# A change to a kernel

A Trainium2 kernel in raw Bass. Each change is traced through the code before it is run; then its result is given, and at the end why.

## The inputs

From the reference program:

~~~python
kernel_name = 'mk_gps_d1_gnn_r16_cf8a9a'
~~~

The reference program's inputs, by name, type and shape:

~~~text
x: float32 [6250, 256]
src: int32 [100000]
dst: int32 [100000]
L0_gnn_W1: float32 [256, 256]
L0_gnn_b1: float32 [256]
L0_gnn_W2: float32 [256, 256]
L0_gnn_b2: float32 [256]
L0_mix_Wq: float32 [256, 256]
L0_mix_Wkv: float32 [512, 256]
L0_mix_Wproj: float32 [256, 256]
L0_mix_bproj: float32 [256]
L0_ffn_Wr: float32 [256, 8]
L0_ffn_br: float32 [8]
L0_ffn_ln_g: float32 [8, 256]
L0_ffn_ln_b: float32 [8, 256]
L0_ffn_W1: float32 [8, 256, 1024]
L0_ffn_b1: float32 [8, 1024]
L0_ffn_W2: float32 [8, 1024, 256]
L0_ffn_b2: float32 [8, 256]
~~~

## The kernel

This version passes the check below. Parts that the changes do not touch are left out, as marked.

~~~python
import concourse.bass as bass
from concourse import mybir
from contextlib import ExitStack
F32 = mybir.dt.float32
F32R = mybir.dt.float32r
I32 = mybir.dt.int32
BF16 = mybir.dt.bfloat16
ALU = mybir.AluOpType
ACT = mybir.ActivationFunctionType
AX = mybir.AxisListType
DVE_ENGINE, PE_ENGINE = mybir.EngineType.DVE, mybir.EngineType.PE
P = 128
N, D, E = 6250, 256, 100000
NT = -(-N // P)
TAIL = N - (NT - 1) * P
ET = -(-E // P)
EPAD = ET * P - E
PAD_DST = 1 << 14
SPI = 17
STEPS = NT * SPI
assert STEPS >= ET + NT - 1
DX = D + 4
MID = NT * P // 2
BLOCKS = NT + STEPS - (ET + NT - 1)
PAIRS = BLOCKS // 2
assert BLOCKS % 2 == 0 and PAIRS % 2 == 0
SG = -(-STEPS // P)
# ... lines 28 to 32 left out
assert all((t * ROWS_INV) >> 16 == t // ROWS for t in range(ET))
# ... lines 34 to 49 left out
SP_P, SP_W = 125, 800
assert SP_P * SP_W == E
XCH = 7
XIN = NT // XCH
assert NT % XCH == 0
# ... lines 55 to 58 left out
def gps_layer(nc, x, src, dst, wqkv, wproj, bproj, gw1, gb1, gw2, gb2, wr, br, wide, vectors, out):
    whole = ExitStack()
    sems = {}
    def sem(name):
        if name not in sems:
            sems[name] = nc.alloc_semaphore(name=name)
        return sems[name]
# ... lines 66 to 71 left out
    def dram(name, shape, dt):
        return nc.dram_tensor(name, shape, dt, kind="Internal").ap()
    def sb(ctx, name, shape, dt=F32):
        return ctx.enter_context(nc.sbuf_tensor(name, shape, dt))
# ... lines 76 to 79 left out
    def link(eng, s, ins):
        tallies[s] = tallies.get(s, 0) + 1
        ins.then_inc(sem(s), 1)
        eng.wait_ge(sem(s), tallies[s])
# ... lines 84 to 90 stand in the diff
    w_lo = dram("w_lo", [P, NT * SPLIT], F32)
    e_dst_rows = e_dst.rearrange("(t p) o -> t (p o)", p=P)
    e_src_rows = e_src.rearrange("(t p) o -> t (p o)", p=P)
    def by_turn(eng, body):
# ... lines 95 to 100 left out
    with whole, nc.allow_non_contiguous_dma("a few columns of one word"):
        node = sb(whole, "node", [P, BLOCKS, D])
        ident = sb(whole, "ident", [P, P])
        ones = sb(whole, "ones", [P, P])
        dis = sb(whole, "dis", [P, BLOCKS])
# ... lines 106 to 113 left out
        slot_row = sb(whole, "slot_row", [P, SC], I32)
        slot_sum = sb(whole, "slot_sum", [P, SC], I32)
        slot_pick = sb(whole, "slot_pick", [P, SC, 2])
        which_i = sb(whole, "which_i", [1, FT], I32)
        acc_ctx = ExitStack()
        acc = sb(acc_ctx, "acc", [P, BLOCKS * D])
        accv = acc[:, :].rearrange("p (t d) -> p t d", d=D)
# ... lines 121 to 124 left out
        srcs = sb(steps_ctx, "srcs", [P, ET], I32)
        words = sb(steps_ctx, "words", [1, SG * P], I32)
# ... lines 127 to 133 left out
        assert GP * 4 >= ET + NT - 1
        pre_ctx = ExitStack()
        first = sb(pre_ctx, "first", [P, SG], I32)
        tile_no = sb(pre_ctx, "tile_no", [P, SG])
        s_no = sb(pre_ctx, "s_no", [P, SG])
        iota_s = sb(pre_ctx, "iota_s", [P, SG * P])
        s_no2 = sb(pre_ctx, "s_no2", [P, 2, 4])
# ... lines 141 to 146 stand in the diff
            eng.dma_start(first[1:P, 0:1], edges[P:P * P].rearrange("(p w) -> p w", w=P)[:, 0:1]).then_inc(sem(name), 16)
            eng.dma_start(first[:, 1:SG - 1, None], mid[:, :, 0:1]).then_inc(sem(name), 16)
            eng.dma_start(first[0:ET - 1 - (SG - 1) * P, SG - 1:SG],
                          edges[(SG - 1) * P * P:end].rearrange("(p w) -> p w", w=P)[:, 0:1]).then_inc(sem(name), 16)
            eng.dma_start(first[ET - 1 - (SG - 1) * P:ET - (SG - 1) * P, SG - 1:SG],
                          edges[end:end + 1].rearrange("(p w) -> p w", w=1)).then_inc(sem(name), 16)
# ... lines 153 to 159 stand in the diff
            scan = sb(ph, "scan", [SP_P, SP_W])
            onesr = sb(ph, "onesr", [SP_P, SP_W])
            rank = sb(ph, "rank", [SP_P, SP_W])
            rank_i = sb(ph, "rank_i", [SP_P, SP_W], I32)
            tri = sb(ph, "tri", [P, P])
            bcur = sb(ph, "bcur", [SP_P, 1])
            base = sb(ph, "base", [SP_P, 1])
            shift = sb(ph, "shift", [SP_P, 1])
            viol = sb(ph, "viol", [SP_P, 1])
            flag = sb(ph, "flag", [1, 1], I32)
            padd = sb(ph, "padd", [1, EPAD], I32)
            pads = sb(ph, "pads", [1, EPAD], I32)
            ps = banks(ph, 2)
            with nc.Block() as block:
                @block.sync
                def _(sp):
                    sp.dma_start(d_pm[:, 0:SP_W], dst.rearrange("(p w) -> p w", w=SP_W)).then_inc(sem("dpm"), 16)
                    sp.wait_ge(sem("edge_mem"), 4)
                    with nc.allow_non_contiguous_dma("one word per row of edges"):
                        sp.dma_start(d_pm[0:SP_P - 1, SP_W:SP_W + 1],
                                     dst.rearrange("(p w) -> p w", w=SP_W)[1:SP_P, 0:1]).then_inc(sem("dpm_next"), 16)
                        first_of_tiles(sp, dst, "first")
                    sp.dma_start(e_dst[0:E, :].rearrange("(a b) o -> a (b o)", a=32),
                                 dst.rearrange("(a b) -> a b", a=32)).then_inc(sem("copy_d"), 16)
                    sp.dma_start(e_dst[E:ET * P, :].rearrange("n o -> o n"), padd[:, :]).then_inc(sem("copy_d"), 16)
                    sp.dma_start(e_src[0:E, :].rearrange("(a b) o -> a (b o)", a=32),
# ... lines 186 to 192 stand in the diff
                    pool.memset(ident[:, :], 0.0).then_inc(sem("consts"), 1)
                    pool.memset(onesr[:, :], 1.0).then_inc(sem("consts"), 1)
                    pool.memset(valid[:, :], 1.0).then_inc(sem("consts"), 1)
# ... lines 196 to 209 left out
                    pool.affine_select(out=tile_no[:, :], in_=tile_no[:, :], compare_op=ALU.is_gt, fill=float(PAD_DST), base=ET,
# ... lines 211 to 226 left out
                    with pool.If(unordered > 0):
                        for s, n in (("copy_d", 32), ("copy_s", 32), ("spm", 16), ("first", 64)):
                            pool.wait_ge(sem(s), n)
                        pool.wait_ge(sem("ranked"), 1)
                        with pool.Fori(0, SP_W) as j:
                            pool.tensor_copy(b_i[:, 0:1], rank_i[:, bass.ds(j, 1)]).then_inc(sem("ord_col"), 1)
                            pool.tensor_copy(b_i[:, 1:2], d_pm[:, bass.ds(j, 1)]).then_inc(sem("ord_col"), 1)
                            pool.tensor_copy(b_i[:, 2:3], s_pm[:, bass.ds(j, 1)]).then_inc(sem("ord_col"), 1)
                            pool.wait_ge(sem("ord_col"), j * 3 + 3)
                            pool.nop(nofuse=True)
                            pool.indirect_dma_start(e_dst, bass.IndirectOffsetOnAxis(ap=b_i[:, 0:1], axis=0),
                                                    b_i[:, 1:2], None).then_inc(sem("ord_dma"), 16)
                            pool.indirect_dma_start(e_src, bass.IndirectOffsetOnAxis(ap=b_i[:, 0:1], axis=0),
# ... lines 240 to 246 left out
                def _(v):
                    v.memset(padd[:, :], PAD_DST).then_inc(sem("edge_mem"), 1)
                    v.memset(pads[:, :], 0).then_inc(sem("edge_mem"), 1)
                    v.memset(d_pm[:, SP_W:SP_W + 1], PAD_DST).then_inc(sem("edge_mem"), 1)
                    v.memset(first[:, :], 0).then_inc(sem("edge_mem"), 1)
                    v.memset(zero[:, :], 0.0).then_inc(sem("zeroed"), 1)
                    v.memset(dis[:, NT:BLOCKS], 0.0)
                    v.memset(node[:, NT - 1:BLOCKS, :], 0.0).then_inc(sem("tail0"), 1)
                    v.wait_ge(sem("dpm"), 16)
                    v.wait_ge(sem("dpm_next"), 16)
                    link(v, "ord", v.tensor_scalar(b_i[:, :], d_pm[:, :], 7, None, ALU.arith_shift_right))
                    link(v, "ord", v.tensor_tensor(mask[:, :], b_i[:, 0:SP_W], b_i[:, 1:SP_W + 1], ALU.is_gt))
# ... lines 259 to 263 left out
                    with v.If(unordered > 0):
                        link(v, "ord2", v.tensor_scalar(b_f[:, :], b_i[:, :], float(NT - 1), None, ALU.min))
# ... lines 266 to 270 left out
                        with v.Fori(0, NT) as b:
                            n = b * per + done
                            v.tensor_scalar(mask[:, :], b_f[:, 0:SP_W], bcur[:, :], None, ALU.is_equal).then_inc(sem("ord2"), 1)
                            v.wait_ge(sem("ord2"), n + 1)
                            v.tensor_tensor_scan(scan[:, :], onesr[:, :], mask[:, :], 0.0, ALU.mult, ALU.add).then_inc(sem("ord2"), 1)
                            v.wait_ge(sem("ord2"), n + 2)
                            v.tensor_copy(viol[:, :], scan[:, SP_W - 1:SP_W]).then_inc(sem("ord_tot"), 1)
                            v.wait_ge(sem("ord_sum"), b + 1)
                            v.tensor_tensor(shift[:, :], ps[0][0:SP_P, 0:1], base[:, :], ALU.add).then_inc(sem("ord2"), 1)
                            v.wait_ge(sem("ord2"), n + 3)
                            v.scalar_tensor_tensor(scan[:, :], scan[:, :], shift[:, :], mask[:, :], ALU.add, ALU.mult).then_inc(sem("ord2"), 1)
                            v.wait_ge(sem("ord2"), n + 4)
                            v.tensor_tensor(rank[:, :], rank[:, :], scan[:, :], ALU.add).then_inc(sem("ord2"), 1)
                            v.tensor_tensor(base[:, :], base[:, :], ps[1][0:SP_P, 0:1], ALU.add).then_inc(sem("ord2"), 1)
# ... lines 285 to 288 left out
                def _(t):
                    t.wait_ge(sem("consts"), 15)
                    t.wait_ge(sem("viol"), 1)
                    t.matmul(ps[0][0:1, 0:1], viol[:, :], ones[0:SP_P, 0:1], start=True, stop=True).then_inc(sem("viol_sum"), 1)
                    t.wait_ge(sem("flag"), 1)
                    unordered = t.value_load(flag[0:1, 0:1], min_val=0, max_val=1)
                    with t.If(unordered > 0):
                        with t.Fori(0, NT) as b:
                            t.wait_ge(sem("ord_tot"), b + 1)
                            t.matmul(ps[0][0:SP_P, 0:1], tri[0:SP_P, 0:SP_P], viol[:, :], start=True, stop=True)
                            t.matmul(ps[1][0:SP_P, 0:1], ones[0:SP_P, 0:SP_P], viol[:, :], start=True, stop=True).then_inc(sem("ord_sum"), 1)
# ... lines 300 to 302 left out
        with ExitStack() as ph:
            ctx_name[0] = "prep"
            tb_i = sb(ph, "tb_i", [P, SG], I32)
            tb = sb(ph, "tb", [P, SG])
            before = sb(ph, "before", [P, SG, SG * P], BF16)
            t_i = sb(ph, "t_i", [P, SG], I32)
            b_s = sb(ph, "b_s", [P, SG])
            b_128 = sb(ph, "b_128", [P, SG])
            word_i = sb(ph, "word_i", [P, SG], I32)
            turn_i = sb(ph, "turn_i", [P, SG], I32)
            word_f = sb(ph, "word_f", [P, SG])
# ... lines 314 to 319 stand in the diff
            hi_b = sb(ph, "hi_b", [P, STEPS - 1], BF16)
            hi_hot = sb(ph, "hi_hot", [P, HI, STEPS - 1], BF16)
            lo_flat = acc[:, :].bitcast(BF16)
            lo_hot = lo_flat.rearrange("p (l s) -> p l s", l=LO)
# ... lines 324 to 345 left out
            with nc.Block() as block:
                @block.sync
                def _(sp):
                    full = ET // P * P
                    sp.wait_ge(sem("copy_s"), 32)
                    sp.dma_start(rows_i[:, 1, 0:SG - 1, :], e_src_rows[0:full, :].rearrange("(g p) w -> p g w", p=P)
                                 ).then_inc(sem("rows_s"), 16)
                    sp.dma_start(rows_i[0:ET - full, 1, SG - 1, :], e_src_rows[full:ET, :]).then_inc(sem("rows_s"), 16)
# ... lines 354 to 360 left out
                    for i, (w, b) in enumerate(((gw1, gb1), (gw2, gb2))):
# ... lines 362 to 365 left out
                        sp.dma_start(w_r[:, :, :], wr.rearrange("(c p) n -> p c n", p=P)).then_inc(sem("weights"), 16)
                        sp.dma_start(b_r[:, :], br[None, :].to_broadcast([P, NX])).then_inc(sem("weights"), 16)
                    sp.wait_ge(sem("words"), 16)
                    sp.wait_ge(sem("weights"), 9 * 16)
# ... lines 370 to 378 stand in the diff
                    for g in range(SG):
                        pool.wait_ge(sem("t_i"), g + 1)
                        at = bass.IndirectOffsetOnAxis(ap=t_i[:, g:g + 1], axis=0)
                        pool.indirect_dma_start(rows_i[:, 0, g, :], None, e_dst_rows, at).then_inc(sem("rows_d"), 16)
                    pool.wait_ge(sem("counted"), 2)
                    pool.memset(acc[:, NT * D:BLOCKS * D], 0.0).then_inc(sem("acc_tail"), 1)
                @block.vector
                def _(v):
                    v.wait_ge(sem("first"), 64)
                    v.wait_ge(sem("prep_c"), 4)
                    link(v, "prp", v.tensor_scalar(tb_i[:, :], first[:, :], 7, None, ALU.arith_shift_right))
                    link(v, "prp", v.scalar_tensor_tensor(tb[:, :], tb_i[:, :], float(NT - 1), tile_no[:, :], ALU.min, ALU.add))
# ... lines 391 to 393 left out
                                        ALU.is_ge).then_inc(sem("before"), 1)
# ... lines 395 to 404 left out
                    link(v, "prp", v.tensor_scalar(turn_i[:, :], t_i[:, :], float(ROWS_INV), None, ALU.mult))
                    link(v, "prp", v.tensor_scalar(turn_i[:, :], turn_i[:, :], 16, None, ALU.arith_shift_right))
                    link(v, "prp", v.scalar_tensor_tensor(word_f[:, :], turn_i[:, :], -float(ROWS), t_i[:, :], ALU.mult, ALU.add))
                    link(v, "prp", v.scalar_tensor_tensor(word_f[:, :], t_i[:, :], float(LOW), word_f[:, :], ALU.mult, ALU.add))
                    v.tensor_scalar(word_i[:, :], word_f[:, :], float(LOW), None, ALU.add).then_inc(sem("word_i"), 1)
                    link(v, "prp", v.tensor_scalar(b_128[:, :], b_s[:, :], float(P), None, ALU.mult))
                    v.wait_ge(sem("tiles2"), 1)
                    for c, n in enumerate(CNT_P):
                        v.scalar_tensor_tensor(b_s2[0:n, c, :], s_no2[0:n, c, :], 1.0, ps_tiles2[0:n, 4 * c:4 * c + 4],
                                               ALU.add, ALU.subtract).then_inc(sem("b_s2"), 1)
                    for c, n in enumerate(CNT_P):
# ... lines 416 to 418 left out
                    def means(lo, hi):
                        for c in range(lo, hi):
                            v.wait_ge(sem(f"x_in{c}"), 16)
                            if c == XIN - 1:
# ... lines 423 to 429 stand in the diff
                                        ALU.subtract, ALU.min).then_inc(sem("rows_b"), 1)
                    for j, (lo, hi) in enumerate(((0, 4 * P), (4 * P, STEPS - 1))):
                        v.wait_ge(sem("rows_t"), j + 1)
                        v.tensor_copy(z_i[:, lo:hi], ps_dst[:, lo:hi]).then_inc(sem("z_i"), 1)
                    v.wait_ge(sem("z_i"), 2)
                    v.tensor_scalar(hi_i[:, :], z_i[:, :], 5, None, ALU.arith_shift_right).then_inc(sem("hi_i"), 1)
                    v.wait_ge(sem("hi_i"), 1)
                    v.scalar_tensor_tensor(lo_b[:, :], hi_i[:, :], -float(LO), z_i[:, :], ALU.mult, ALU.add
                                           ).then_inc(sem("lo_b"), 1)
                    v.wait_ge(sem("hi_b"), 1)
                    for h in range(HI):
                        v.tensor_scalar(hi_hot[:, h, :], hi_b[:, :], float(h), None, ALU.is_equal).then_inc(sem("hots"), 1)
# ... lines 442 to 448 stand in the diff
                    v.tensor_tensor(sq[:, :], stat[:, :, 2], stat[:, :, 5], ALU.add).then_inc(sem("sq"), 1)
                    v.wait_ge(sem("gap"), 1)
                    v.scalar_tensor_tensor(gap[:, :], gap[:, :], float(D) / 4.0, gap[:, :], ALU.mult, ALU.mult).then_inc(sem("gap"), 1)
# ... lines 452 to 454 left out
                    v.tensor_scalar(rstd0[:, :], sq[:, :], 1.0 / D, LN_EPS, ALU.mult, ALU.add).then_inc(sem("var"), 1)
# ... lines 456 to 460 left out
                    v.scalar_tensor_tensor(nmr0[:, :], mean2[:, :], -0.5, rstd0[:, :], ALU.mult, ALU.mult).then_inc(sem("nmr"), 1)
# ... lines 462 to 468 left out
                    v.tensor_tensor(by_x[:, :], rstd0[:, :], dis[:, 0:NT], ALU.mult).then_inc(sem("by"), 1)
                    v.tensor_tensor(by_1[:, :], nmr0[:, :], dis[:, 0:NT], ALU.mult).then_inc(sem("by"), 1)
                    v.wait_ge(sem("by"), 2)
                    for c in range(XIN):
                        for k in SCALE_V:
                            i = c * XCH + k
                            v.tensor_scalar(accv[:, i, :], node[:, i, :], by_x[:, i:i + 1], by_1[:, i:i + 1], ALU.mult, ALU.add
                                            ).then_inc(sem("scaled_v"), 1)
                @block.tensor
                def _(t):
                    for s in range(SG):
                        t.wait_ge(sem("before"), s + 1)
# ... lines 481 to 484 left out
                    for c, n in enumerate(CNT_P):
# ... lines 486 to 498 left out
                    t.wait_ge(sem("rows_f"), 2)
                    for g in range(SG):
                        n = min(P, ET - g * P)
                        ins = t.transpose(ps_src[:, g * P:g * P + n], rows_f[0:n, g, :], ident[0:n, 0:n])
# ... lines 503 to 513 left out
                    for c, n in enumerate(CNT_P):
# ... lines 515 to 521 left out
                    for c, n in enumerate(CNT_P):
                        t.wait_ge(sem("cnt_t"), c + 1)
                        for g in range(4):
                            ins = t.matmul(ps_deg, cnt_t[0:n, c, g, :], bind[0:n, c, g, :],
                                           start=(c == 0 and g == 0), stop=(c == 1 and g == 3))
# ... lines 527 to 532 stand in the diff
                                    x[c * XCH * P:(c * XCH + n) * P, :].rearrange("(t p) d -> p t d", p=P)
                                    ).then_inc(sem(f"x_in{c}"), 16)
                    a.wait_ge(sem("tail0"), 1)
                    a.dma_start(node[0:TAIL, NT - 1, :], x[(NT - 1) * P:N, :]).then_inc(sem("x_last"), 16)
                    for j, (lo, hi) in enumerate(ROW_COLS):
                        a.wait_ge(sem("z_i"), j + 1)
# ... lines 539 to 548 stand in the diff
                    a.wait_ge(sem("var"), 1)
                    a.activation(rstd0[:, :], rstd0[:, :], ACT.Sqrt).then_inc(sem("std"), 1)
                    count_out(a, 0, 64, P, lambda to, of: a.activation(to, of, ACT.Copy))
                    count_out(a, 1, 160, GP, lambda to, of: a.activation(to, of, ACT.Copy))
                    a.wait_ge(sem("cnt_tp"), 2)
                    a.wait_ge(sem("cnt_t"), 1)
                    a.activation(cnt_t[0:GP - P, 1, :, :].rearrange("p g d -> p (g d)"), ps_tp[1][0:GP - P, :], ACT.Copy
# ... lines 556 to 559 left out
                    for c in range(XIN):
                        for k in SCALE_A:
                            i = c * XCH + k
                            a.activation(accv[:, i, :], node[:, i, :], ACT.Identity, scale=by_x[:, i:i + 1], bias=by_1[:, i:i + 1]
                                         ).then_inc(sem("scaled_a"), 1)
        pre_ctx.close()
        retire("zeroed")
        def gathers(pool, layer, rows):
            for n in range(ET):
                if n >= ROWS:
                    pool.wait_ge(sem(f"summed{layer}"), n - ROWS + NT)
                pool.indirect_dma_start(rows[:, n % ROWS, :], None, table[layer],
                                        bass.IndirectOffsetOnAxis(ap=srcs[:, n:n + 1], axis=0)
                                        ).then_inc(sem(f"slot_{n % ROWS}"), 16)
        def tiles_here(sp, layer):
            for n in range(ET):
                sp.wait_ge(sem(f"slot_{n % ROWS}"), (n // ROWS + 1 + layer * -(-(ET - n % ROWS) // ROWS)) * 16)
# ... lines 577 to 582 left out
        def block_of(s):
            _, regs = nc.values_load_multi_w_load_instructions(words[0:1, s:s + 1], engines=(DVE_ENGINE,), min_val=LOW, max_val=ET * LOW + LOW - 1,
                                                               skip_runtime_bounds_check_because="the count in a word is 1 to ET")
            return ((s + 1 - (regs[0] >> 6)) * D).with_bounds(min_val=0, max_val=(BLOCKS - 1) * D)
        def tile_of(t, s):
            word = t.value_load(words[0:1, s:s + 1], min_val=LOW, max_val=ET * LOW + LOW - 1)
            return ((word & (LOW - 1)) * D).with_bounds(min_val=0, max_val=(ROWS - 1) * D), word >> 6
        def step_add(v, layer, s, block):
# ... lines 591 to 593 left out
            to = acc[:, bass.ds(block, D)]
            v.tensor_tensor(to, to, step_ps[s % PSB][:, 0:D], ALU.add).then_inc(sem(f"added{layer}"), 1)
        def step_sum(t, layer, s, slot, here):
# ... lines 597 to 600 left out
            t.matmul(step_ps[s % PSB][:, 0:D], sel[:, s % SELS, :], rows_flat[:, bass.ds(slot, D)], start=True, stop=True
# ... lines 602 to 624 left out
        def tile(buf, t):
            return dense(buf[:, bass.ds(t, 1), :])
        with ExitStack() as ph:
# ... lines 628 to 638 left out
            with nc.Block() as block:
# ... lines 640 to 646 left out
                def _(a):
                    def one(i, is_first):
                        if not is_first:
                            a.wait_ge(sem("m_xt_ps"), i)
                        a.activation(xc[:, :], tile(node, i), ACT.Identity, scale=rstd0[:, bass.ds(i, 1)],
                                     bias=nmr0[:, bass.ds(i, 1)]).then_inc(sem("m_xc"), 1)
                        a.wait_ge(sem("m_xt_ps"), i + 1)
                        a.activation(xt[:, :, :].rearrange("p c n -> p (c n)"), ps_t[:, 0:KC * P], ACT.Copy
# ... lines 655 to 661 left out
                        a.activation(vv[:, :], ps_v[:, 0:D], ACT.Copy).then_inc(sem("m_v"), 1)
# ... lines 663 to 665 left out
                def _(v):
# ... lines 667 to 681 left out
                    for c in range(KC):
                        v.tensor_tensor(ctx_q[:, c, 0:P].rearrange("p (h d) -> p h d", d=HD),
                                        ps_c[:, c * P:(c + 1) * P].rearrange("p (h d) -> p h d", d=HD),
                                        hmask[:, c, 4 * c:4 * c + 4, None].to_broadcast([P, 4, HD]), ALU.mult
                                        ).then_inc(sem("ctx"), 1)
                        v.tensor_scalar(ks_h[:, c, :], hmask[:, c, :], ps_k[:, c:c + 1], None, ALU.mult
                                        ).then_inc(sem("ctx"), 1)
                @block.tensor
                def _(t):
# ... lines 691 to 693 left out
                    def between(i, k):
# ... lines 695 to 712 left out
                        if k == 13:
                            t.wait_ge(sem("m_k"), i + 1)
                            t.wait_ge(sem("m_v"), i + 1)
                            for c in range(KC):
                                t.matmul(ps_c[:, c * P:(c + 1) * P], vv[:, c * P:(c + 1) * P], qk[:, c * P:(c + 1) * P],
                                         start=False, stop=False, skip_group_check=True)
                                ins = t.matmul(ps_k[:, c:c + 1], qk[:, c * P:(c + 1) * P], valid[:, bass.ds(i, 1)],
# ... lines 720 to 726 left out
        def slots(eng, body, lag=LAG):
            def peeled(n):
                body(n, n % 2, lambda d: 0 <= n - d < PAIRS)
            for n in range(4):
                peeled(n)
            with eng.Fori(2, PAIRS // 2 - 1) as turn_no:
                for q in range(2):
                    body(turn_no * 2 + q, q, lambda d: True)
            for n in range(PAIRS - 2, PAIRS + lag):
                peeled(n)
        def later(eng, name, count, n, d):
            if not isinstance(n, int) or n - d >= 0:
                eng.wait_ge(sem(name), count)
        def pair(buf, n):
            return buf[:, bass.ds(n * 2, 2), :]
        def flat2(ap):
            return ap.rearrange("p h d -> p (h d)")
        def conv_scalar(a, layer, more=None, lag=LAG):
            def scale(n, q):
                later(a, f"c_t{layer}", n - 1, n, 2)
                for h in range(2):
                    a.activation(sc[q][:, h, :], tile(accv, n * 2 + h), ACT.Copy, scale=dis[:, bass.ds(n * 2 + h, 1)]
                                 ).then_inc(sem(f"c_sc{layer}"), 1)
            def body(n, q, has):
                if has(-1):
                    scale(n + 1, 1 - q)
                if has(0):
                    a.wait_ge(sem(f"c_t{layer}"), n + 1)
                    later(a, f"c_m{layer}", n - 1, n, 2)
                    a.activation(aggt[q][:, :], ps_t[q][:, :], ACT.Copy).then_inc(sem(f"c_at{layer}"), 1)
                if has(2):
# ... lines 758 to 760 left out
                if more:
                    more(n, q, has)
            scale(0, 0)
            slots(a, body, lag)
        def conv_tensor(t, layer, more=None, lag=LAG):
            def body(n, q, has):
                if has(0):
# ... lines 768 to 772 left out
                if has(1):
# ... lines 774 to 781 left out
                if more:
                    more(n, q, has)
            slots(t, body, lag)
        def conv_vector(v, layer, n, q, has):
            if has(1):
# ... lines 787 to 792 left out
            if has(2):
# ... lines 794 to 802 left out
        with ExitStack() as ph:
            ctx_name[0] = "c0"
            work = sb(ph, "work0", [P, 10, 2 * D])
            sc, aggt, zz, ez, hh = conv_views(work)
            bk = banks(ph, 5)
            ps_t, ps_z, ps_m = bk[0:2], bk[2:4], bk[4]
            with nc.Block() as block:
# ... lines 810 to 821 stand in the diff
                        if has(2):
                            pool.wait_ge(sem("c_h0"), n - 1)
                            pool.tensor_tensor(pair(accv, n - 2), hh[q][:, :].rearrange("p (h d) -> p h d", h=2),
                                               dis[:, bass.ds((n - 2) * 2, 2), None].to_broadcast([P, 2, D]), ALU.mult
                                               ).then_inc(sem("c_u0"), 1)
# ... lines 827 to 835 left out
                def _(a):
                    a.wait_ge(sem("ctx_w"), 1)
                    a.activation(ctx_q[:, :, :].rearrange("p c o -> p (c o)"), ps_m[:, :], ACT.Copy).then_inc(sem("ctx_s"), 1)
                    conv_scalar(a, 0)
                @block.vector
                def _(v):
                    slots(v, lambda n, q, has: conv_vector(v, 0, n, q, has))
        with ExitStack() as ph:
# ... lines 844 to 858 left out
            with nc.Block() as block:
# ... lines 860 to 866 left out
                def _(a):
# ... lines 868 to 878 left out
                    def one(i, is_first):
                        if not is_first:
                            a.wait_ge(sem("a_t"), i)
                        a.activation(qc[:, :], tile(node, i), ACT.Copy).then_inc(sem("a_qc"), 1)
# ... lines 883 to 888 left out
                        a.activation(qt[:, :, :].rearrange("p c n -> p (c n)"), ps_t[:, 0:KC * P], ACT.Copy
# ... lines 890 to 893 left out
                        a.activation(whi[:, :], wraw[:, :], ACT.Copy).then_inc(sem("w_hi"), 1)
                        a.wait_ge(sem("a_t2"), i + 1)
                        a.activation(qdt[:, :, :].rearrange("p c n -> p (c n)"), ps_t2[:, 0:KC * P], ACT.Copy
# ... lines 897 to 900 left out
                        a.activation(mixb[:, :], ps_o[:, 0:D], ACT.Copy).then_inc(sem("a_mix"), 1)
# ... lines 902 to 908 left out
                def _(v):
                    def between(i, k):
# ... lines 911 to 914 left out
                        if k == 5:
# ... lines 916 to 922 left out
                            v.tensor_tensor(qd[:, :].rearrange("p (h d) -> p h d", d=HD),
                                            tile(node, i).rearrange("p (h d) -> p h d", d=HD),
                                            den[:, :, None].to_broadcast([P, HEADS, HD]), ALU.mult
# ... lines 926 to 974 left out
        with ExitStack() as ph:
# ... lines 976 to 981 left out
            n_hi = 2 * XCH * SC
            hi_hot = [flat_work[:, q * n_hi:(q + 1) * n_hi].rearrange("p (u s) -> p u s", s=SC) for q in range(2)]
            lo_hot = [sb(ph, f"lo_hot{q}", [P, 2, XCH, P], F32R) for q in range(2)]
            hi_id = [sb(ph, f"hi_id{q}", [P, 2, XCH, SC], F32R) for q in range(2)]
            pos_i, hi_i, lo_i = (sb(ph, n, [P, 2, NT], I32) for n in ("pos_i", "hi_i", "lo_i"))
            hi_c = sb(ph, "hi_c", [P, XIN, 2 * XCH])
            lo_c = sb(ph, "lo_c", [P, XIN, 2 * XCH])
# ... lines 989 to 996 left out
            stat = sb(ph, "statf", [P, BLOCKS, 6])
# ... lines 998 to 1013 left out
            n_i = sb(ph, "n_i", [P, NX], I32)
# ... lines 1015 to 1021 left out
            with nc.Block() as block:
                @block.sync
                def _(sp):
                    for c in range(XIN):
                        n = XCH - (c == XIN - 1)
                        sp.wait_ge(sem("c_u1"), -(-(c + 1) * XCH // 2))
                        sp.dma_start(sums[1 + c * XCH * P:1 + (c * XCH + n) * P, :].rearrange("(t p) d -> p t d", p=P),
                                     node[:, c * XCH:c * XCH + n, :]).then_inc(sem("f_sums"), 16)
                    sp.dma_start(sums[1 + (NT - 1) * P:1 + N, :], node[0:TAIL, NT - 1, :]).then_inc(sem("f_sums"), 16)
                    sp.wait_ge(sem("c_u1"), PAIRS)
                    sp.dma_start(sums[1 + N:1 + N + TS, :].rearrange("(t p) d -> p t d", p=P),
                                 node[:, BLOCKS - 2:BLOCKS, :]).then_inc(sem("f_sums"), 16)
                    sp.dma_start(rows_x[0:1, :], acc[0:1, (BLOCKS - 2) * D:(BLOCKS - 2) * D + DX]).then_inc(sem("f_rows"), 16)
                    sp.wait_ge(sem("f_w"), 3)
                    for c in range(XIN):
                        sp.wait_ge(sem("f_xn2"), (c + 1) * XCH)
                        sp.dma_start(rows_x[1 + c * XCH * P:1 + (c + 1) * XCH * P, :].rearrange("(t p) d -> p t d", p=P),
                                     xnv[:, c * XCH:(c + 1) * XCH, :]).then_inc(sem("f_rows"), 16)
                    sp.wait_ge(sem("f_sums"), (XIN + 2) * 16)
                    sp.wait_ge(sem("f_rows"), (XIN + 1) * 16)
                @block.gpsimd
                def _(pool):
# ... lines 1044 to 1064 left out
                    def body(n, q, has):
                        if has(2):
# ... lines 1067 to 1069 left out
                            pool.tensor_tensor(xs[q][:, :, :], pair(node, n - 2),
# ... lines 1071 to 1074 left out
                            pool.tensor_tensor(pair(node, n - 2), pair(node, n - 2),
# ... lines 1076 to 1079 left out
                def _(a):
                    def copies(n, q, has):
                        if has(3):
                            a.wait_ge(sem("f_t"), n - 2)
                            later(a, "f_l", n - 4, n, 5)
                            a.activation(xst[1 - q][:, :], ps_xt[1 - q][:, :], ACT.Copy).then_inc(sem("f_at"), 1)
# ... lines 1086 to 1093 left out
                    a.wait_ge(sem("c_u1"), PAIRS)
                    a.wait_ge(sem("f_rows"), 16)
                    with a.Fori(0, XIN) as c:
                        for k in range(XCH):
                            i = c * XCH + k
                            a.activation(dense(xnv[:, bass.ds(i, 1), 0:D]), tile(node, i), ACT.Identity, scale=both[:, bass.ds(i, 1)],
                                         bias=nmr[:, bass.ds(i, 1)]).then_inc(sem("f_xn2"), 1)
                    a.wait_ge(sem("f_ids"), 1)
                    for c in range(XIN):
# ... lines 1103 to 1105 left out
                        for k in range(XCH):
                            i = c * XCH + k
                            a.activation(hi_id[c % 2][:, :, k, :],
                                         hi_hot[c % 2][:, k::XCH, :], ACT.Copy, scale=ids[:, i:i + 1]
                                         ).then_inc(sem("f_hid"), 1)
                @block.tensor
                def _(t):
                    for c in range(KC):
                        ins = t.matmul(ps_l[:, BLOCKS * NX:(BLOCKS + 1) * NX], ones[:, :], w_r[:, c, :],
                                       start=(c == 0), stop=(c == KC - 1))
                    ins.then_inc(sem("f_ws"), 1)
                    def router(n, q, has):
                        if has(3):
# ... lines 1119 to 1124 left out
                        if has(4):
                            t.wait_ge(sem("f_at"), n - 3)
                            for h in range(2):
                                for c in range(KC):
                                    j = h * KC + c
                                    ins = t.matmul(ps_l[:, bass.ds((n * 2 - 8 + h) * NX, NX)], xst[q][:, j * P:(j + 1) * P],
# ... lines 1131 to 1138 left out
                    for c in range(XIN):
                        t.wait_ge(sem("f_lot"), c + 1)
                        t.wait_ge(sem("f_hid"), (c + 1) * XCH)
                        for k in range(XCH):
                            for j in range(2):
                                ins = t.matmul(ps_z[j][:, 0:SC], lo_hot[c % 2][:, j, k, :], hi_id[c % 2][:, j, k, :],
                                               start=(c == 0 and k == 0), stop=(c == XIN - 1 and k == XCH - 1),
# ... lines 1146 to 1148 left out
                def _(v):
# ... lines 1150 to 1153 left out
                    def body(n, q, has):
                        conv_vector(v, 1, n, q, has)
                        if has(3):
                            v.wait_ge(sem("f_xs"), n - 2)
                            for h in range(2):
                                v.bn_stats(dense(stat[:, bass.ds((n - 3) * 2 + h, 1), :]), xs[1 - q][:, h, :]
                                           ).then_inc(sem("f_s"), 1)
                    slots(v, body, 3)
                    v.wait_ge(sem("f_s"), BLOCKS)
# ... lines 1163 to 1166 left out
                    link(v, "f_v", v.scalar_tensor_tensor(gap[:, :], gap[:, :], float(D) / 4.0, gap[:, :], ALU.mult, ALU.mult))
                    link(v, "f_v", v.tensor_tensor(sq[:, :], sq[:, :], gap[:, :], ALU.add))
                    link(v, "f_v", v.tensor_scalar(var_f[:, :], sq[:, :], 1.0 / D, None, ALU.mult))
                    link(v, "f_v", v.tensor_scalar(mean_f[:, :], mean2[:, :], 0.5, None, ALU.mult))
# ... lines 1171 to 1173 left out
                    v.wait_ge(sem("f_l"), PAIRS)
                    link(v, "f_v", v.tensor_copy(w_sum[:, :], ps_l[:, BLOCKS * NX:(BLOCKS + 1) * NX]))
                    link(v, "f_v", v.tensor_tensor(eb[:, :, :], b8(mean), b49(w_sum[:, :]), ALU.mult))
# ... lines 1177 to 1180 left out
                    link(v, "f_v", v.tensor_tensor(both[:, :], rstd[:, :], rstd[:, :], ALU.mult))
                    link(v, "f_v", v.tensor_tensor(both[:, :], both[:, :], var, ALU.mult))
                    v.tensor_scalar(both[:, :], both[:, :], LN_EPS, None, ALU.add).then_inc(sem("f_var"), 1)
                    link(v, "f_v", v.tensor_tensor(lg[:, :, :], lg[:, :, :], b8(rstd[:, :]), ALU.mult))
# ... lines 1185 to 1190 left out
                    v.scalar_tensor_tensor(nmr[:, :], mean, -1.0, both[:, :], ALU.mult, ALU.mult).then_inc(sem("f_nmr"), 1)
# ... lines 1192 to 1211 left out
                    for j in range(2):
                        v.tensor_tensor(xnv[:, :, D + j], top[:, j, :], small[:, :], ALU.mult).then_inc(sem("f_w"), 1)
                    link(v, "f_v", v.tensor_tensor(ec[:, :, :], oh[0][:, :, :], oh[1][:, :, :], ALU.add))
                    v.tensor_tensor(ec[:, :, :], ec[:, :, :], b8(valid[:, :]), ALU.mult).then_inc(sem("f_m"), 1)
# ... lines 1216 to 1229 left out
                    v.tensor_scalar(which_i[:, :], which[:, :], 1.0, float(-1), ALU.mult, ALU.add).then_inc(sem("f_which"), 1)
# ... lines 1231 to 1242 left out
                    v.tensor_copy(hi_c[:, :, :].rearrange("p c (j t) -> p j c t", j=2),
                                  hi_i[:, :, :].rearrange("p j (c t) -> p j c t", c=XIN)).then_inc(sem("f_hi"), 1)
# ... lines 1245 to 1248 left out
                    for c in range(XIN):
                        if c >= 2:
                            v.wait_ge(sem("f_hid"), (c - 1) * XCH)
                        v.tensor_tensor(hi_hot[c % 2][:, :, :], places[:, None, 0:SC].to_broadcast([P, 2 * XCH, SC]),
                                        hi_c[:, c, :, None].to_broadcast([P, 2 * XCH, SC]), ALU.is_equal).then_inc(sem("f_hot"), 1)
# ... lines 1254 to 1259 left out
                    v.wait_ge(sem("f_inv"), XIN)
# ... lines 1261 to 1274 left out
        with ExitStack() as ph:
# ... lines 1276 to 1305 left out
            with nc.Block() as block:
                @block.sync
                def _(sp):
                    def first_half(q, e):
# ... lines 1310 to 1312 left out
                        sp.dma_start(vec[q][:, 0:O_B2], vectors[:, bass.ds(e * SMALL, O_B2)]).then_inc(sem(f"load_{q}"), 16)
# ... lines 1314 to 1397 left out
                def _(pool):
                    def gather(n, q, is_first):
                        if not is_first:
                            pool.wait_ge(sem("e_t"), n - 1)
                        pool.tensor_copy(g_row[q][:, :], slot_row[:, bass.ds(n * 2, 2)]).then_inc(sem("e_row"), 1)
# ... lines 1403 to 1415 left out
                    def one(n, q, is_first, is_last):
# ... lines 1417 to 1423 left out
                        pool.tensor_copy(g_sum[q][:, :], slot_sum[:, bass.ds(n * 2, 2)]).then_inc(sem("e_sum"), 1)
# ... lines 1425 to 1515 left out
~~~

## The check

Each version is built for the chip and then run in the instruction-level simulator with its race detector on. The run must end, and the outputs must be finite and agree with the reference within bounds. A version can fail by a data race, a semaphore race, a deadlock, NaN or inf, wrong values, a read of memory that it has not written, or a refusal by the build. The simulator fills memory that was never written with NaN and refuses most reads of bytes that still belong to an earlier tile. The race detector takes semaphore waits and drains, with what follows from them, as order. Queue order serves between TensorE's matmuls and transposes, except in the row-tile case below; on another engine it does not order a compute instruction's write after an earlier compute instruction's read, whatever the distance. It also counts as data races, when nothing orders them, two engines on one PSUM bank and 32-partition quadrant, reads included; two matmuls from different row tiles of one tiling mode into one bank and quadrant; and two Pool instructions in which different Q7 cores both read or both write the same 16 partitions, the cores being counted from each operand's start partition. A wait on an engine's compute instruction covers its earlier compute instructions. Most reads of SBUF or PSUM bytes last written under another tensor's name are refused, padding included.

## Change 1, to the kernel above

~~~diff
--- before.py
+++ after.py
@@ -84,7 +84,8 @@
     e_dst = dram("edges_dst", [ET * P, 1], I32)
     e_src = dram("edges_src", [ET * P, 1], I32)
     tab_d = dram("step_words", [SG * P], I32)
-    table = [dram(f"rows_layer{i}", [n * P, D], F32) for i, n in enumerate((NT, BLOCKS))]
+    table = [dram(f"rows_layer{i}", [n * P, D], F32) for i, n in enumerate((NT, NT))]
+    table_rows = [t.rearrange("(p t) d -> p t d", t=NT) for t in table]
     rows_x = dram("rows_x", [1 + NT * P, DX], F32)
     sums = dram("sums", [1 + N + TS, D], F32)
     w_hi = dram("w_hi", [P, NT * SPLIT], F32)
@@ -141,6 +142,7 @@
         iota_k = sb(pre_ctx, "iota_k", [P, NT])
         ident_b = sb(pre_ctx, "ident_b", [P, P], BF16)
         ones_b = sb(pre_ctx, "ones_b", [P, 1], BF16)
+        s_pm = sb(pre_ctx, "s_pm", [SP_P, SP_W], I32)
         def first_of_tiles(eng, edges, name):
             mid = edges[P * P:P * P * (SG - 1)].rearrange("(g p w) -> p g w", p=P, w=P)
             end = (ET - 1) * P
@@ -153,7 +155,6 @@
         with ExitStack() as ph:
             ctx_name[0] = "order"
             d_pm = sb(ph, "d_pm", [SP_P, SP_W + 1], I32)
-            s_pm = sb(ph, "s_pm", [SP_P, SP_W], I32)
             b_i = sb(ph, "b_i", [SP_P, SP_W + 1], I32)
             b_f = sb(ph, "b_f", [SP_P, SP_W + 1])
             mask = sb(ph, "mask", [SP_P, SP_W])
@@ -186,7 +187,6 @@
                                  src.rearrange("(a b) -> a b", a=32)).then_inc(sem("copy_s"), 16)
                     sp.dma_start(e_src[E:ET * P, :].rearrange("n o -> o n"), pads[:, :]).then_inc(sem("copy_s"), 16)
                     sp.dma_start(s_pm[:, :], src.rearrange("(p w) -> p w", w=SP_W)).then_inc(sem("spm"), 16)
-                    sp.wait_ge(sem("spm"), 16)
                 @block.gpsimd
                 def _(pool):
                     pool.memset(ones[:, :], 1.0).then_inc(sem("consts"), 1)
@@ -314,6 +314,8 @@
             rows_i = sb(ph, "rows_i", [P, 2, SG, P], I32)
             rows_b = sb(ph, "rows_b", [P, SG, P], BF16)
             rows_f = sb(ph, "rows_f", [P, SG, P])
+            src_hi = sb(ph, "src_hi", [P, SG, P], I32)
+            src_lo = sb(ph, "src_lo", [P, SG, P], I32)
             z_i = sb(ph, "z_i", [P, STEPS - 1], I32)
             hi_i = sb(ph, "hi_i0", [P, STEPS - 1], I32)
             lo_b = sb(ph, "lo_b", [P, STEPS - 1], BF16)
@@ -370,9 +372,10 @@
                     for c in range(XIN):
                         sp.wait_ge(sem("scaled_v"), (c + 1) * len(SCALE_V))
                         sp.wait_ge(sem("scaled_a"), (c + 1) * len(SCALE_A))
-                        sp.dma_start(table[0][c * XCH * P:(c + 1) * XCH * P, :].rearrange("(t p) d -> p t d", p=P),
+                        sp.dma_start(table_rows[0][:, c * XCH:(c + 1) * XCH, :],
                                      accv[:, c * XCH:(c + 1) * XCH, :]).then_inc(sem("tab0"), 16)
                     sp.wait_ge(sem("tab0"), XIN * 16)
+                    sp.wait_ge(sem("spm"), 16)
                 @block.gpsimd
                 def _(pool):
                     pool.wait_ge(sem("copy_d"), 32)
@@ -423,7 +426,16 @@
                                 v.wait_ge(sem("x_last"), 16)
                             for t in range(c * XCH, (c + 1) * XCH):
                                 v.bn_stats(stat[:, t, :], node[:, t, :]).then_inc(sem("stat"), 1)
-                    means(0, 2)
+                    v.wait_ge(sem("rows_s"), 32)
+                    parts = (slice(0, P), slice(0, SG - 1)), (slice(0, ET % P), slice(SG - 1, SG))
+                    for ps_, gs in parts:
+                        v.tensor_scalar(src_hi[ps_, gs, :], rows_i[ps_, 1, gs, :], 7, None, ALU.arith_shift_right).then_inc(sem("src_hi"), 1)
+                        v.tensor_scalar(src_lo[ps_, gs, :], rows_i[ps_, 1, gs, :], P - 1, None, ALU.bitwise_and).then_inc(sem("src_lo"), 1)
+                    for i, (ps_, gs) in enumerate(parts):
+                        v.wait_ge(sem("src_hi"), i + 1)
+                        v.wait_ge(sem("src_lo"), i + 1)
+                        v.scalar_tensor_tensor(rows_f[ps_, gs, :], src_lo[ps_, gs, :], float(NT), src_hi[ps_, gs, :], ALU.mult, ALU.add
+                                               ).then_inc(sem("rows_f"), 1)
                     v.wait_ge(sem("rows_d"), SG * 16)
                     for g in range(SG):
                         v.tensor_scalar(rows_b[:, g, :], rows_i[:, 0, g, :], b_128[:, g:g + 1], float(P),
@@ -442,7 +454,7 @@
                     v.wait_ge(sem("lo_b"), 1)
                     for l in range(LO):
                         v.tensor_scalar(lo_hot[:, l, :], lo_b[:, :], float(l), None, ALU.is_equal).then_inc(sem("hots"), 1)
-                    means(2, XIN)
+                    means(0, XIN)
                     v.wait_ge(sem("stat"), NT)
                     v.tensor_tensor(mean2[:, :], stat[:, :, 1], stat[:, :, 4], ALU.add).then_inc(sem("mean2"), 1)
                     v.tensor_tensor(gap[:, :], stat[:, :, 1], stat[:, :, 4], ALU.subtract).then_inc(sem("gap"), 1)
@@ -527,6 +539,7 @@
                     ins.then_inc(sem("deg"), 1)
                 @block.scalar
                 def _(a):
+                    a.wait_ge(sem("rows_d"), SG * 16)
                     for c in range(XIN):
                         n = XCH - (c == XIN - 1)
                         a.dma_start(node[:, c * XCH:c * XCH + n, :],
@@ -539,10 +552,6 @@
                         a.activation(dloc[:, lo:hi], ps_dst[:, lo:hi], ACT.Copy).then_inc(sem("dloc"), 1)
                     a.wait_ge(sem("hi_i"), 1)
                     a.activation(hi_b[:, :], hi_i[:, :], ACT.Copy).then_inc(sem("hi_b"), 1)
-                    a.wait_ge(sem("rows_s"), 32)
-                    n = ET % P
-                    a.activation(rows_f[:, 0:SG - 1, :], rows_i[:, 1, 0:SG - 1, :], ACT.Copy).then_inc(sem("rows_f"), 1)
-                    a.activation(rows_f[0:n, SG - 1, :], rows_i[0:n, 1, SG - 1, :], ACT.Copy).then_inc(sem("rows_f"), 1)
                     for j, (lo, hi) in enumerate(((0, 4 * P), (4 * P, ET))):
                         a.wait_ge(sem("rows_t"), j + 3)
                         a.activation(srcs[:, lo:hi], ps_src[:, lo:hi], ACT.Copy).then_inc(sem("srcs"), 1)
@@ -810,12 +819,14 @@
                 @block.sync
                 def _(sp):
                     def body(n, q, has):
-                        if has(2):
+                        if has(2) and not (isinstance(n, int) and (n - 2) * 2 >= NT - 1):
                             sp.wait_ge(sem("c_u0"), n - 1)
-                            sp.dma_start(table[1][bass.ds((n - 2) * 2 * P, 2 * P), :].rearrange("(h p) d -> p h d", p=P),
-                                         pair(accv, n - 2)).then_inc(sem("tab1"), 16)
+                            sp.dma_start(table_rows[1][:, bass.ds((n - 2) * 2, 2), :], pair(accv, n - 2)).then_inc(sem("tab1"), 16)
+                        elif has(2) and (n - 2) * 2 == NT - 1:
+                            sp.wait_ge(sem("c_u0"), n - 1)
+                            sp.dma_start(table_rows[1][:, NT - 1:NT, :], accv[:, NT - 1:NT, :]).then_inc(sem("tab1"), 16)
                     slots(sp, body)
-                    sp.wait_ge(sem("tab1"), PAIRS * 16)
+                    sp.wait_ge(sem("tab1"), -(-NT // 2) * 16)
                 @block.gpsimd
                 def _(pool):
                     def body(n, q, has):
~~~

### Trace

1. Hunks in order.
   - Table: `table[1]` shrinks to NT*P rows; `table_rows` views both tables as (p t).
   - `s_pm` moves from phase "order" to `pre_ctx`.
   - SP drops its `spm` wait in "order".
   - "prep" gains `src_hi` and `src_lo`, int32 [P,SG,P].
   - SP writes table 0 through `table_rows` and waits `spm` at the end of "prep".
   - Vector's `means(0, 2)` gives way to a `rows_s` wait and the computation of `rows_f`; `means(0, XIN)` follows the one-hots.
   - Scalar waits `rows_d` before loading x and loses both `rows_f` copies.
   - Layer-1 SP writes skip blocks past NT; the last wait becomes ceil(NT/2)*16.

2. Constants: NT = 49, TAIL = 106, ET = 782, STEPS = 833, BLOCKS = 49 + 833 - 830 = 52, PAIRS = 26, SG = 7, ET % P = 14.

3. Does the new index match the new layout? Node s = t*128 + p now sits at row p*49 + t. The code forms `src_lo * NT + src_hi` with src_lo = s & 127 and src_hi = s >> 7. Node 0 gives 0. Node 6249 (t = 48, p = 105) gives 5193, and the largest is 127*49 + 47 = 6270, below 6272. Padding sources are 0 and give row 0. All values are below 2^24, so the fp32 arithmetic is exact, and `rows_f` is still F32 on its way to the transpose. Both tables change together, and `gathers` uses the same `srcs` for each. Values agree.

4. Part shapes: first [128, 6, 128], then [14, 1, 128]. The loads fill `rows_i[:, 1, 0:SG-1, :]` and `rows_i[0:ET - full, 1, SG-1, :]`, with ET - full = 14. Vector waits `rows_s` at 32, which is the full count of both DMAs. The transpose reads `rows_f[0:n, g, :]` with n = 14 for g = 6. No unwritten byte is read.

5. Operand rules. Shift and `bitwise_and` run int32 to int32 with integer immediates; the Trainium skill's DVE scalar-operand page says raw-bit mode keeps these exact. `scalar_tensor_tensor` on two int32 tensors into F32 has the form of the existing `word_f` line. All operands start at partition 0, so no quadrants differ.

6. Same-engine read after write: `src_hi` and `src_lo` are each incremented by their writers, and the reader waits i + 1 on both. The increments come from one in-order engine. `rows_f` reaches 2, as TensorE's `t.wait_ge(sem("rows_f"), 2)` expects, and the printed scalar increments are gone. No double count.

7. Can the new scalar wait on `rows_d` close a cycle? `rows_d` comes from Pool gathers after `t_i`. Before the change scalar blocked on `z_i`, which comes after `rows_d` through `rows_b` and `rows_t`. So only its x loads could have been upstream, and their first printed reader is `means`. That now runs after the one-hots. SP issues the `rows_s` loads after `copy_s` alone, first in its stream. The chain rows_s, rows_f, rows_d, rows_b, rows_t, z_i, means has no backward edge.

8. Waits lost with the removed copies. `rows_f` at 2 used to imply that scalar had passed `dloc` and `hi_b`, hence that vector's `z_i` reads of `ps_dst` were over. Now TensorE may start the `ps_src` transposes straight after the `ps_dst` ones, while vector and scalar read `ps_dst`. Is a bank shared? Each of the two needs two banks (896 and 782 fp32 columns). Their bank assignment and TensorE lines 486 to 498 are left out. Separate banks make it clean; a shared one would be a collision. The printed lines prove neither. The two copy loops treat them as distinct names with four `rows_t` counts, 1 and 2 for dst, 3 and 4 for src.

9. Later banks: `srcs` copies still wait `rows_t` 3 and 4, and TensorE's later matmuls remain behind in its order. `count_out` stays after the `srcs` copies on scalar. Nothing printed changes there.

10. `s_pm` lifetime. The DMA may still be in flight when "order" ends. Its bytes stay allocated until `pre_ctx.close()`, and SP waits `spm` at 16 before then. The unordered branch on Pool waits `("spm", 16)` itself. Semaphores such as `first` and `copy_s` already carry into "prep" with the same values, so this carry is of a kind in use.

11. x loads and `node`: the final tile waits `tail0`, and chunk 6 loads only six tiles, 42 to 47, beside the memset at 48. `means(0, XIN)` waits each `x_in{c}` at 16 and `x_last` for the last chunk; `stat` reaches 49. Scaling comes later on vector.

12. Table 0: chunk c writes columns 7c to 7c+6 of [128, 49, 256] from a same-shaped slice. The last ends at 49. The wait of XIN*16 is unchanged.

13. Layer 1, `slots` by hand. n = 0, 1: `has(2)` is False and both branches fall. n = 2: pair 0, t 0 and 1, wait `c_u0` 1. The loop covers n = 4 to 23; n is not an int, so the first branch is taken, with t at most 42 and 43. Peeled n = 24: t 44, 45. n = 25: t 46, 47 (46 < 48). n = 26: 48 >= 48 refuses the first branch, the `elif` matches and writes t 48 alone after `c_u0` 25. n = 27: offset 50, nothing. DMAs: pairs 0 to 24, 25 of them, and -(-49 // 2) = 25. Exact, so no hang.

14. Blocks 49 to 51 are no longer stored; sources stay below N, so no gather reads them. `accv` pair 25 is still written by Pool and finishes inside the block.

15. Space: "prep" grows by 3200 + 2*3584 = 10368 bytes per partition. Printed large tiles (node and acc 53248 each, `before` 12544, `rows_*` 12544, z/hi/lo/hot buffers and others) leave room under 208 KiB, but many allocations are left out, so the total cannot be formed.

16. Weighing: indices, counts and lifetimes all close. The riskiest new access is the early `ps_src` transpose beside the `ps_dst` reads, resting on unseen bank assignment; next is unseen space. The riskiest printed access, the `rows_f` read by TensorE, is closed by `t.wait_ge(sem("rows_f"), 2)`. A pass is forecast; a bank race is the main alternative.

Verdict before the run: it passes the check (chance of passing: 75 in 100).

### Result

The version passed the check. It also gave the right result on a Trainium2 chip.

## Why change 1 passed

A near version failed with a data race:

~~~text
RaceCondition: Single-core race (core 0)
WRITE(before) without proper synchronization with prior op WRITE(s_pm) that updates spm to 16, but this WRITE only waited on spm >= 0. The prior op is SDMA packets on HWDGE queue of SP (qSPDynamicHW) engines 0,1,2,3,4 (#10 on engine 0).
Prior Instruction I-63 :  SP DMACopy out=[dt.int32@s_pm_set:[[800, 125], [1, 800]]] in=[dt.int32@src_set:[[800, 125], [1, 800]]] queue=qSPDynamicHW mode=Copy oob_is_err=True cce_op=AluOpType.bypass single_packet=False ant_dge_precooked=True  update:S[spm]+=16
[cut]
~~~

From that version to this one (the hunks that bear on the fault; 3 others are left out):

~~~diff
--- before.py
+++ after.py
@@ -143,4 +143,5 @@
         ident_b = sb(pre_ctx, "ident_b", [P, P], BF16)
         ones_b = sb(pre_ctx, "ones_b", [P, 1], BF16)
+        s_pm = sb(pre_ctx, "s_pm", [SP_P, SP_W], I32)
         def first_of_tiles(eng, edges, name):
             mid = edges[P * P:P * P * (SG - 1)].rearrange("(g p w) -> p g w", p=P, w=P)
@@ -155,5 +156,4 @@
             ctx_name[0] = "order"
             d_pm = sb(ph, "d_pm", [SP_P, SP_W + 1], I32)
-            s_pm = sb(ph, "s_pm", [SP_P, SP_W], I32)
             b_i = sb(ph, "b_i", [SP_P, SP_W + 1], I32)
             b_f = sb(ph, "b_f", [SP_P, SP_W + 1])
~~~

The easiest place to break is `s_pm`. The change drops SP's `sp.wait_ge(sem("spm"), 16)` from the end of "order", so the load `sp.dma_start(s_pm[:, :], ...)` may still be writing when that phase closes.

In the near version `s_pm` was still allocated from `ph`. Its bytes were freed at the end of "order" and the "prep" tensor `before` took some of them. The message names exactly this: `WRITE(before)` against `WRITE(s_pm)`, with the write having "only waited on spm >= 0". On `spm`, only the full 16 shows that the DMA has landed; the Trainium skill's DMA page says the same.

Here `s_pm = sb(pre_ctx, "s_pm", ...)` keeps the bytes until `pre_ctx.close()`. Before that, SP ends "prep" with `sp.wait_ge(sem("spm"), 16)`. Pool's reader in the unordered branch waits `spm` at 16 by itself.

The three other hunks that differ from the near version are not shown. In this version `float(NT)`, `t=NT` and the table size agree, so row p*49 + t is both written and gathered. The layer-1 stores number 25, which equals `-(-NT // 2)`.

The trace in hindsight. The forecast was right. Step 10 decided it: `s_pm` stays allocated to `pre_ctx.close()`, with the `spm` wait ahead of that. The near version lacked that longer allocation. Step 16 ranks other accesses as riskier, but step 10's reasoning closes the real one.

No step's conclusion proved false. Step 5 credits its page with too much: the raw-bit section lists AND, OR, XOR and logical shifts as exact, not the arithmetic shift used here, which the kernel already applied to int32 tensors. Recounted: BLOCKS 52, largest row 6270, 24 pair stores plus one single store make 25, growth 10368 bytes.

Step 8 (PSUM banks of `ps_src` and `ps_dst`) and step 15 (space) rested on left-out lines, and step 13's trip n = 27 takes `LAG` from one. The pass settles these doubts for the checker: no bank conflict was reported and the build found room. The right result on the chip was observed as well.

To carry over. When a DMA's completion wait is moved to a later phase, check that its destination is allocated from a scope that outlives that wait; otherwise a tensor of the next phase can take the bytes while the DMA is still writing.
